# A change to a kernel

A Trainium2 kernel in raw Bass. Each change is traced through the code before it is run; then its result is given, and at the end why.

## The inputs

From the reference program:

~~~python
kernel_name = 'mk_adaln_attn_ffn_d1_seqx_r4_bd2cd5'
~~~

The reference program's inputs, by name, type and shape:

~~~text
x: float32 [16, 256, 256]
itok_B_0_8: int32 [16]
itok_B_0_15: int32 [16]
L0_cond_W1: float32 [10, 256, 64]
L0_cond_b1: float32 [10, 64]
L0_cond_W2: float32 [10, 64, 256]
L0_cond_b2: float32 [10, 256]
L0_cond_gamma: float32 [10, 256]
L0_cond_beta: float32 [10, 256]
L0_attn_segment_pos: int32 [2, 512]
L0_attn_Wq: float32 [256, 256]
L0_attn_Wk: float32 [16, 256]
L0_attn_Wv: float32 [16, 256]
L0_attn_Wf: float32 [256, 256]
L0_attn_bf: float32 [256]
L0_cond2_fc1_w: float32 [1024, 256]
L0_cond2_fc1_b: float32 [1024]
L0_cond2_fc2_w: float32 [192, 1024]
L0_cond2_fc2_b: float32 [192]
L0_cond2_experts_w: float32 [16, 64, 1024]
L0_cond2_experts_b: float32 [16, 64]
L0_ffn_w1_w: float32 [1024, 256]
L0_ffn_w1_s: float32 [1024]
L0_ffn_w2_w: float32 [1024, 256]
L0_ffn_w2_s: float32 [1024]
L0_ffn_h1_w: float32 [1024, 1024]
L0_ffn_h1_s: float32 [1024]
L0_ffn_h2_w: float32 [1024, 1024]
L0_ffn_h2_s: float32 [1024]
L0_ffn_w3_w: float32 [256, 1024]
L0_ffn_w3_s: float32 [256]
~~~

## The kernel

This version passes the check below. Parts that the changes do not touch are left out, as marked.

~~~python
from contextlib import ExitStack
import numpy as np
import concourse.bass as bass
from concourse import mybir
F32 = mybir.dt.float32
F32R = mybir.dt.float32r
BF16 = mybir.dt.bfloat16
I32 = mybir.dt.int32
U16 = mybir.dt.uint16
ALU = mybir.AluOpType
ACT = mybir.ActivationFunctionType
AX = mybir.AxisListType
P = 128
B, T, D = 16, 256, 256
KD = D // P
NT = T // P
TOK = B * T
L, A = 10, 64
NH, HD = 16, 16
NP = NH // 2
SLOT = 64
MAX_ROW = 3 * HD
SLOTS = 3
V_ROWS = ((MAX_ROW + 2, 14), (SLOT + MAX_ROW + 2, 2))
HID = 1024
KH = HID // P
# ... lines 27 to 30 left out
HEAD = 1
# ... lines 32 to 49 left out
OP_RING = 3
# ... lines 51 to 65 left out
FIRST_BANKS = (4, 5, 6, 7, 4, 5, 0, 1)
# ... lines 67 to 72 left out
def build(nc, x_t, x_tok, lang, expert, cond_w1, cond_w2, cond_vec, w_q, w_kv, w_f, b_f, ident_d, mask_d, key_row_d,
          fc1_w, fc1_b, fc2_w, fc2_b, exp_w, exp_b, ffn_d, hid_d, ffn_s, out_t):
    ctx = ExitStack()
    with ctx:
        def sb(name, shape, dt=F32, where=ctx):
            return where.enter_context(nc.sbuf_tensor(name, shape, dt))
        def sem(name):
            return ctx.enter_context(nc.semaphore(name))
        banks = [ctx.enter_context(nc.psum_tensor(f"bank{i}", [P, 512], F32)) for i in range(8)]
        ring, side, max_bank, score_bank = banks[0:2], banks[2:4], banks[4:6], banks[6:8]
# ... lines 83 to 107 left out
        for name in """
                sp_settled pool_settled dve_settled raw_loaded const_loaded ffn_copied ffn_loaded const_made ident_made row_made
                front_loaded hidden_mm hidden_out adapted_mm u_out norm_t_mm norm_t_out q_mm q_hi q_low q_moved kv_mm keys_hi keys_out kv_out v_t_mm values_out
# ... lines 111 to 117 stand in the diff
                comb_made comb_checked comb_stored low_step bits_max bits_summed flag_ready
                yc_loaded yc_hi yc_split resid2_loaded sil_ready prod_ready in_mm h_mm w3_part out_mm
# ... lines 120 to 128 left out
        one = ExitStack()
        fc1_raw = sb("fc1_raw", [P, KD, HID], F32, one)
        xt = sb("xt", [P, KD, T], F32, one)
        xtok = sb("xtok", [P, NT, D], F32, one)
        w1c = sb("w1c", [P, KD, P], F32, one)
        w2c = sb("w2c", [A + 1, D], F32, one)
        vec = sb("vec", [P, 5], F32, one)
        wq = sb("wq", [P, KD, D], F32, one)
        wkv = sb("wkv", [P, KD, P], F32, one)
        h_t = sb("h_t", [A + 1, T], F32, one)
        u = sb("u", [P, NT, D], F32, one)
        stats = sb("stats", [P, NT, 6], F32, one)
        moments = sb("moments", [P, NT, 2], F32, one)
        veps = sb("veps", [P, NT], F32, one)
        half = sb("half", [P, NT], F32, one)
        rstd = sb("rstd", [P, NT], F32, one)
        norm = sb("norm", [P, NT, D], F32, one)
# ... lines 146 to 154 left out
        neg_max = sb("neg_max", [P, NT, NP, 2], F32, one)
        m2 = sb("m2", [P, NT, 2, 2, NP], F32, one)
# ... lines 157 to 164 left out
        wf = sb("wf", [P, KD, D], F32, one)
        bf = sb("bf", [P, KD], F32, one)
# ... lines 167 to 174 stand in the diff
        comb = [sb("comb0", [P, 8, HALF], F32, one), comb1]
        one.close()
# ... lines 177 to 204 left out
        def is_first(n):
            return isinstance(n, int) and n == 0
        def all_iterations(eng, iteration):
            iteration(-1, 2, True, True, False, False)
            iteration(0, 0, True, True, True, False)
            with eng.Fori(0, (B - 4) // SLOTS) as third:
                for step in (1, 2, 3):
                    iteration(SLOTS * third + step, step % SLOTS, True, True, True, True)
# ... lines 213 to 215 left out
        def settle(eng, name):
            eng.sem_inc(s[name], 1)
# ... lines 218 to 223 stand in the diff
                sp.dma_start(xt[:, :, :], x_t[:, :, bass.ds(n * T, T)]).then_inc(s["front_loaded"], 16)
                if is_first(n):
# ... lines 226 to 231 stand in the diff
                    settle(sp, "sp_settled")
                sp.dma_start(xtok[:, :, :], x_tok[bass.ds(n, 1)].rearrange("a p t d -> p (a t) d")).then_inc(s["front_loaded"], 16)
                sp.dma_start(vec[:, :], cond_vec[bass.ds(l, 1)].rearrange("a p c -> p (a c)")).then_inc(s["front_loaded"], 16)
            def load_resid(b):
# ... lines 236 to 241 stand in the diff
                for i, part in enumerate((q_high, q_rest, q_high)):
                    for par in range(2):
                        row = SLOT * par + HD * i
                        sp.dma_start(q_t[slot][row:row + HD, :, :].bitcast(F32), part[:, par, :].bitcast(F32)).then_inc(s["q_moved"], 16)
            def move_maxima(n, slot):
                sp.wait_ge(s["max_t_out"], n + 1)
                settle(sp, "sp_settled")
# ... lines 249 to 252 left out
            def store_x1(b):
                sp.wait_ge(s["x1_out"], HEAD + KD * (b + 1))
                sp.dma_start(x1_scratch[:, :, bass.ds(b * T, T)], x1[:, :, :]).then_inc(s["x1_stored"], 16)
# ... lines 256 to 297 left out
            sp.dma_start(ident[:, :], ident_d).then_inc(s["const_loaded"], 16)
            sp.dma_start(wq[:, :, :], w_q).then_inc(s["const_loaded"], 16)
            sp.dma_start(wkv[:, :, :], w_kv).then_inc(s["const_loaded"], 16)
            sp.dma_start(wf[:, :, :], w_f).then_inc(s["const_loaded"], 16)
            sp.dma_start(bf[:, :], b_f).then_inc(s["const_loaded"], 16)
# ... lines 303 to 309 left out
            load_front(1)
            sp.wait_ge(s["const_made"], 1)
            move_queries(0, 0)
            load_front(2)
            sp.wait_ge(s["const_made"], 3)
            move_queries(1, 1)
            move_maxima(0, 0)
            load_front(3)
# ... lines 318 to 321 left out
                sp.dma_start(comb[c][:, A21, :], hid_d[c, :, 3, :]).then_inc(comb_loaded[c % 2], 16)
            store_ffn()
# ... lines 324 to 330 stand in the diff
                    move_maxima(b + 1, (step + 1) % SLOTS)
# ... lines 332 to 337 stand in the diff
            move_maxima(B - 2, (B - 2) % SLOTS)
            sp.wait_ge(s["fc1_split"], KD)
            sp.dma_start(fc2_raw[:, :, :], fc2_w).then_inc(s["fc2_loaded"], 16)
# ... lines 341 to 346 stand in the diff
            ids = expert_ids(0)
            sp.wait_ge(s["adapted_mm"], B)
# ... lines 349 to 361 stand in the diff
                load_x(t + 1)
                ids = expert_ids(t + 1)
# ... lines 364 to 393 left out
        def _(pool):
            for name in HEAD_STARTED:
                pool.sem_inc(s[name], HEAD)
            nc.gpsimd.memset(q_t[0][:, :, :].bitcast(F32), 0.0).then_inc(s["const_made"], 1)
# ... lines 398 to 407 stand in the diff
            nc.gpsimd.tensor_copy(ident_b[:, :], ident[:, :]).then_inc(s["ident_made"], 1)
            def rstd_of(n):
                pool.wait_ge(s["veps_ready"], n + 1)
                if is_first(n):
                    pool.wait_ge(s["const_made"], 2)
                nc.gpsimd.tensor_tensor(rstd[:, :], veps[:, :], half[:, :], ALU.pow).then_inc(s["rstd_ready"], 1)
            def causal(b, f):
                pool.wait_ge(s["exp_done"], UNITS * b + 2 * f + 2)
                settle(pool, "pool_settled")
# ... lines 417 to 421 left out
            def iteration(b, slot, front, maxima, softmax, tail):
                last_front, last_maxima = front and isinstance(b, int) and b == B - 3, maxima and not front
                if softmax:
                    causal(b, 0)
                    causal(b, 1)
                if front:
# ... lines 428 to 430 left out
                elif last_maxima:
                    combine(0, 3)
                if softmax:
# ... lines 434 to 480 left out
        def _(act):
            def hidden(n):
                act.wait_ge(s["hidden_mm"], n + 1)
                nc.scalar.activation(h_t[0:A, :], side[0][0:A, 0:T], ACT.Relu, bias=vec[0:A, 4:5]).then_inc(s["hidden_out"], 1)
            def affine(n):
                act.wait_ge(s["norm_t_mm"], n + 1)
                for k in range(KD):
                    last = nc.scalar.activation(norm_t[:, k, :], side[0][:, k * T:(k + 1) * T], ACT.Identity,
                                                bias=vec[:, 2 + k:3 + k], scale=vec[:, k:k + 1])
                last.then_inc(s["norm_t_out"], 1)
            def queries_high(n):
                act.wait_ge(s["q_mm"], n + 1)
                if not is_first(n):
                    act.wait_ge(s["q_moved"], 96 * n)
                nc.scalar.activation(q_high[:, :, :], ring[0][:, :].rearrange("p (a t) -> p a t", a=2), ACT.Copy, scale=QSCALE).then_inc(s["q_hi"], 1)
            def keys_high(n, slot):
                act.wait_ge(s["kv_mm"], n + 1)
                nc.scalar.activation(kv[:, :], ring[1][:, 0:T], ACT.Copy).then_inc(s["kv_out"], 1)
# ... lines 499 to 502 left out
            def exponential(b, u):
                act.wait_ge(s["score_mm"], UNITS * b + u + 1)
                f, par = u // 2, u % 2
                first = score_fill(f)[0]
# ... lines 507 to 519 stand in the diff
                    act.wait_ge(s["maxima_moved"], 64 * n)
                nc.scalar.activation(m_t[:, :], max_bank[1][0:4 * NP, 0:T], ACT.Copy).then_inc(s["max_t_out"], 1)
            def iteration(b, slot, front, maxima, softmax, tail):
                if front:
                    hidden(b + 2)
                if tail:
                    products_out(b - 1, False)
                    products_out(b - 1, True)
                if softmax and not maxima:
                    act.wait_ge(s["maxima_moved"], 64 * B)
                    store_chunk(0)
                if softmax:
                    for u in range(0, 6):
                        exponential(b, u)
                if front:
# ... lines 535 to 543 stand in the diff
                if softmax:
                    exponential(b, 8)
                if front:
                    keys_high(b + 2, (slot + 2) % SLOTS)
                if softmax:
# ... lines 549 to 551 left out
                if maxima:
                    maxima_out(b + 1)
                if maxima and not front:
# ... lines 555 to 568 left out
            def check_chunk(c):
# ... lines 570 to 574 left out
                nc.scalar.activation(junk[:, :], low_halves(comb[c % 2][:, 0:STORED, :].rearrange("p s c -> p (s c)")), ACT.Copy,
                                     accum_out=low_sums[:, c:c + 1]).then_inc(s["comb_checked"], 1)
            def check_piece(t):
                act.wait_ge(s["comb_checked"], t + 2)
                nc.scalar.activation(junk[:, 0:PIECE], low_halves(ffn_w[:, t * PIECE:(t + 1) * PIECE]), ACT.Copy,
# ... lines 580 to 588 left out
            def cond2_tile(t):
                for m in range(KH):
                    if t == 0 and m == 0:
# ... lines 592 to 599 stand in the diff
                    if m >= 2:
                        act.wait_ge(s["act_ready"], HEAD + KH * t + m - 1)
                    elif t:
                        act.wait_ge(s["act_ready"], HEAD + KH * t)
                    bank = banks[m % 6 if t else FIRST_BANKS[m]]
                    nc.scalar.activation(g_raw[:, m % 2, :], bank[:, :], ACT.Gelu, bias=fc1_bias[:, m:m + 1]).then_inc(s["raw_ready"], 1)
# ... lines 606 to 612 left out
            act.wait_ge(s["raw_ready"], KH * TILES)
            act.sem_inc(s["phase2_over"], 1)
            act.wait_ge(s["phase2_over"], 4)
            def high(pair, o, k):
# ... lines 617 to 622 left out
                elif pair:
# ... lines 624 to 649 left out
                nc.scalar.activation(op_hi[:, o % OP_RING, k], x_blk[:, operand_home(o), k], ACT.Copy).then_inc(s["op_hi"], 1)
            def y_high(t):
                act.wait_ge(s["yc_loaded"], 16 * (t + 1))
                act.wait_ge(s["in_mm"], 2 * KH * (t - 1))
                nc.scalar.activation(yc_hi[:, t % 2], yc[:, :, :], ACT.Copy).then_inc(s["yc_hi"], 1)
# ... lines 655 to 660 left out
            def hidden_layer(pair, layer):
                run, at, o = 2 * pair + layer, HOMES[layer], PRODUCTS * layer
                sc = (SC_H1, SC_H2)[layer]
                def first_product(m):
                    act.wait_ge(s["h_mm"], KB * (PRODUCTS * run + P1) + m + 1)
                    act.wait_ge(s["c12_ready"], HEAD + KB * run)
                    nc.scalar.activation(u2[:, m, :], banks[m][:, :], ACT.Copy).then_inc(s["p1_out"], 1)
# ... lines 668 to 718 left out
        def _(dve):
            def add_adapted(n):
                dve.wait_ge(s["adapted_mm"], n + 1)
                nc.vector.tensor_tensor(u[:, :, :], side[1][:, :].rearrange("p (t d) -> p t d", t=NT), xtok[:, :, :], ALU.add).then_inc(s["u_out"], 1)
                dve.wait_ge(s["u_out"], n + 1)
                for t in range(NT):
                    nc.vector.bn_stats(stats[:, t, :], u[:, t, :]).then_inc(s["stats_ready"], 1)
                dve.wait_ge(s["stats_ready"], NT * (n + 1))
                settle(dve, "dve_settled")
                for t in range(NT):
                    nc.vector.bn_aggr(moments[:, t, :], stats[:, t, :]).then_inc(s["moments_ready"], 1)
                dve.wait_ge(s["moments_ready"], NT * (n + 1))
                nc.vector.tensor_scalar(veps[:, :], moments[:, :, 1], EPS, None, ALU.add).then_inc(s["veps_ready"], 1)
            def normalise(n):
                dve.wait_ge(s["rstd_ready"], n + 1)
                for t in range(NT):
                    nc.vector.tensor_scalar(norm[:, t, :], u[:, t, :], moments[:, t, 0:1], rstd[:, t:t + 1],
                                            ALU.subtract, ALU.mult).then_inc(s["norm_ready"], 1)
            def keys_low(n, slot):
                dve.wait_ge(s["keys_hi"], 2 * (n + 1))
                for par, rows in enumerate((slice(32, 64), slice(96, 128))):
                    nc.vector.tensor_tensor(keys[slot][rows, par, :], kv[rows, :], keys[slot][rows, par, :].bitcast(F32),
                                            ALU.subtract).then_inc(s["keys_out"], 1)
            def queries_low(n):
                dve.wait_ge(s["q_hi"], n + 1)
                nc.vector.scalar_tensor_tensor(out=q_rest[:, :, :], in0=ring[0][:, :].rearrange("p (a t) -> p a t", a=2), scalar=QSCALE,
                                               in1=q_high[:, :, :].bitcast(F32), op0=ALU.mult, op1=ALU.subtract).then_inc(s["q_low"], 1)
# ... lines 746 to 752 stand in the diff
                    at += rows
            def maximum(n, u):
                dve.wait_ge(s["max_mm"], UNITS * n + u + 1)
                t, first, pairs = max_unit(u)
                nc.vector.tensor_reduce(neg_max[:, t, first:first + pairs, :].rearrange("p c a -> p (c a)"),
                                        max_bank[u % 2][:, :].rearrange("p (c k) -> p c k", c=2 * pairs),
                                        AX.X, ALU.max, negate=True).then_inc(s["max_out"], 1)
# ... lines 760 to 764 left out
            def split_maxima(b):
                dve.wait_ge(s["max_out"], UNITS * (b + 1))
                nm = neg_max[:, :, :, :].rearrange("p t c a -> p t a c")
# ... lines 768 to 786 stand in the diff
                    split_fc1(b + 1)
                if maxima:
                    maximum(b + 1, 0)
                    maximum(b + 1, 1)
                if front:
                    add_adapted(b + 2)
                elif maxima:
                    split_x(0)
                else:
                    split_fc2b()
                    split_fc2a()
# ... lines 798 to 823 stand in the diff
                    split_maxima(b + 1)
                if front:
                    values_of(b + 2, (slot + 2) % SLOTS)
                if tail:
                    add_residual(b - 1)
# ... lines 829 to 841 left out
            def split_x(t):
                dve.wait_ge(s["xa_loaded"], 16 * (t + 1))
                if not is_first(t):
# ... lines 845 to 852 left out
            normalise(0)
            queries_low(0)
            keys_low(0, 0)
# ... lines 856 to 871 left out
            def cond2_tile(t, more):
                if not more:
                    fold_low()
                for m in range(KH):
                    dve.wait_ge(s["raw_ready"], KH * t + m + 1)
# ... lines 877 to 887 stand in the diff
                    dve.wait_ge(s["bits_summed"], 1)
# ... lines 889 to 891 left out
                if not is_first(t):
# ... lines 893 to 895 left out
                dve.wait_ge(s["unit_mm"], HEAD + (KH + KD) * t + KH + 2)
# ... lines 897 to 902 stand in the diff
            dve.wait_ge(s["y_ready"], HEAD + 3 * TILES)
# ... lines 904 to 910 left out
            def gated(pair, half, m):
# ... lines 912 to 915 left out
                nc.vector.scalar_tensor_tensor(out=x_blk[:, block, m % KB], in0=banks[(2 * m + 1) % 8][:, :], scalar=SC_W2[:, m:m + 1],
                                               in1=sil[:, m % 2, :], op0=ALU.mult, op1=ALU.mult).then_inc(s["prod_ready"], 1)
# ... lines 918 to 966 left out
            for pair in range(PAIRS):
# ... lines 968 to 984 left out
                for half in range(2):
                    if pair or half:
                        dve.wait_ge(s["out_stored"], HEAD + 16 * (2 * pair + half))
                    for m in range(KD):
                        dve.wait_ge(s["out_mm"], KD * (2 * pair + half) + m + 1)
                        nc.vector.scalar_tensor_tensor(out=outs[:, m, :], in0=banks[4 + 2 * half + m][:, :], scalar=SC_W3[:, m:m + 1], in1=resid2[:, half, m, :],
                                                       op0=ALU.mult, op1=ALU.add).then_inc(s["out_ready"], 1)
        @block.tensor
        def _(pe):
            mm = nc.tensor.matmul
            def adapter_in(n, tail):
# ... lines 996 to 1003 stand in the diff
            def adapter_out(n, tail):
                pe.wait_ge(s["hidden_out"], n + 1)
# ... lines 1006 to 1019 stand in the diff
                last.then_inc(s["norm_t_mm"], 1)
            def project_queries(n, tail):
                pe.wait_ge(s["norm_t_out"], n + 1)
                if tail:
                    pe.wait_ge(s["late_out"], n - 2)
                elif not is_first(n):
                    pe.wait_ge(s["q_low"], n)
                for m in range(KD):
                    for k in range(KD):
                        last = mm(ring[0][:, m * T:(m + 1) * T], wq[:, k, m * P:(m + 1) * P], norm_t[:, k, :], start=k == 0, stop=k == KD - 1)
                last.then_inc(s["q_mm"], 1)
            def project_keys(n, tail):
                if tail:
                    pe.wait_ge(s["early_out"], n - 2)
                elif not is_first(n):
                    pe.wait_ge(s["keys_out"], 2 * n)
                    pe.wait_ge(s["values_out"], 2 * n)
                for k in range(KD):
                    last = mm(ring[1][:, 0:T], wkv[:, k, :], norm_t[:, k, :], start=k == 0, stop=k == KD - 1)
                last.then_inc(s["kv_mm"], 1)
            def values_transposed(n):
                pe.wait_ge(s["kv_out"], n + 1)
                for t in range(NT):
                    last = nc.tensor.transpose(ring[1][:, T + t * P:T + (t + 1) * P], kv[:, t * P:(t + 1) * P], ident[:, :])
                last.then_inc(s["v_t_mm"], 1)
            def max_scores(n, slot, u):
                t, first, pairs = max_unit(u)
                dst = max_bank[u % 2]
                if u == 0:
                    pe.wait_ge(s["q_moved"], 96 * (n + 1))
                    pe.wait_ge(s["keys_out"], 2 * (n + 1))
                    if not is_first(n):
                        pe.wait_ge(s["max_out"], UNITS * n)
                elif u == 1 and not is_first(n):
                    pe.wait_ge(s["max_t_out"], n)
                elif u >= 2:
                    pe.wait_ge(s["max_out"], UNITS * n + u - 1)
                seen = P * (t + 1)
                for c in range(pairs):
                    mm(dst[:, 2 * c * seen:2 * (c + 1) * seen].rearrange("p (a k) -> p a k", a=2), q_t[slot][:, first + c, t * P:(t + 1) * P],
                       keys[slot][:, :, 0:seen], start=c == 0, stop=False)
                diag = dst[:, :].rearrange("p (h k) -> p h k", k=seen)[:, :, seen - P:seen]
                mm(diag, ident_b[:, :], mask[:, 0:2 * pairs, :], start=False, stop=True).then_inc(s["max_mm"], 1)
            def maxima_transposed(n):
                pe.wait_ge(s["m2_ready"], n + 1)
                for t in range(NT):
                    last = nc.tensor.transpose(max_bank[1][0:4 * NP, t * P:(t + 1) * P], m2[:, t].rearrange("p a i c -> p (a i c)"), ident[:, :])
                last.then_inc(s["max_t_mm"], 1)
            def scores(b, slot, u):
                if u == 0:
                    pe.wait_ge(s["maxima_moved"], 64 * (b + 1))
                if u >= 2 or not is_first(b):
                    pe.wait_ge(s["exp_done"], UNITS * b + u - 1)
                first, pairs, k0, q0 = score_fill(u // 2)
                par = u % 2
                mm(score_bank[par][:, :].rearrange("p (c t) -> p c t", c=pairs), keys[slot][:, par, k0:k0 + P], q_t[slot][:, first:first + pairs, q0:T],
                   start=True, stop=True).then_inc(s["score_mm"], 1)
            def products(b, slot, late, maxima):
                pe.wait_ge(s["masked"], FILLS * b + (6 if late else 3))
                if not maxima:
                    pe.wait_ge(s["late_out" if late else "early_out"], b)
                elif late:
# ... lines 1082 to 1086 left out
                for g in (2, 3) if late else (0, 1):
                    at = (g % 2) * T
                    for key_tile in range(NT):
                        for j in range(4):
                            c, par = j // 2, j % 2
                            rows = slice(32 * j, 32 * (j + 1))
                            if key_tile == 0:
                                last = mm(dst[rows, at:at + T], values[slot][:, 0, :], p0[:, g, par, c, :], start=True, stop=False)
                            else:
# ... lines 1096 to 1129 stand in the diff
                passes = [(w, v, k) for w, v in ((fc1_hi, xa_hi), (fc1_hi, xa_lo), (fc1_lo, xa_hi)) for k in range(KD)]
                for i, (w, v, k) in enumerate(passes):
                    last = mm(bank, w[:, k, cols], v[:, k, :], start=i == 0, stop=i == len(passes) - 1)
                last.then_inc(s["unit_mm"], 1)
            def first_tile(m):
                if m == 0:
                    pe.wait_ge(s["fc1_split"], KD)
                    pe.wait_ge(s["xa_split"], HEAD + 1)
                    pe.wait_ge(s["max_out"], UNITS * B)
                elif m == 1:
                    pe.wait_ge(s["max_t_out"], B)
                elif m in (2, 3):
                    pe.wait_ge(s["exp_done"], UNITS * B + m - 3)
                elif m in (4, 5):
                    pe.wait_ge(s["raw_ready"], m - 3)
                else:
                    pe.wait_ge(s["late_out" if m == 6 else "early_out"], B)
                hidden_tile(banks[FIRST_BANKS[m]][:, :], m)
            def iteration(b, slot, front, maxima, softmax, tail):
                ahead = (slot + 1) % SLOTS
                if front:
                    adapter_in(b + 2, tail)
                if tail:
                    products(b - 1, (slot + 2) % SLOTS, False, maxima)
                    products(b - 1, (slot + 2) % SLOTS, True, maxima)
                if front:
                    adapter_out(b + 2, tail)
                if maxima:
                    max_scores(b + 1, ahead, 0)
                    max_scores(b + 1, ahead, 1)
                if softmax and not maxima:
                    first_tile(0)
                    first_tile(1)
                if softmax:
                    scores(b, slot, 0)
                    scores(b, slot, 1)
                if maxima:
                    max_scores(b + 1, ahead, 2)
                    max_scores(b + 1, ahead, 3)
# ... lines 1169 to 1194 stand in the diff
                    scores(b, slot, 7)
                if front:
                    project_queries(b + 2, tail)
                if maxima:
                    max_scores(b + 1, ahead, 8)
                if softmax:
                    scores(b, slot, 8)
                if front:
                    project_keys(b + 2, tail)
                if maxima:
                    max_scores(b + 1, ahead, 9)
                if softmax:
# ... lines 1207 to 1218 stand in the diff
                    scores(b, slot, 11)
                if maxima:
                    maxima_transposed(b + 1)
            pe.wait_ge(s["row_made"], 2)
            adapter_in(0, False)
# ... lines 1224 to 1230 stand in the diff
            all_iterations(pe, iteration)
# ... lines 1232 to 1246 stand in the diff
                    for m in range(KH):
                        if m == 0:
                            pe.wait_ge(s["raw_ready"], KH * t)
                        elif m == 2:
                            pe.wait_ge(s["x1_out"], HEAD + KD * B)
                        elif m >= 6:
                            pe.wait_ge(s["raw_ready"], KH * t + m - 5)
                        hidden_tile(banks[m % 6][:, :], m)
                if not more:
                    pe.wait_ge(s["raw_ready"], KH * t + 3)
                    pe.wait_ge(s["bits_max"], 1)
# ... lines 1258 to 1263 stand in the diff
                        last = mm(banks[6][:, :], w[:, k, :], v(k), start=k == 0 and i == 0, stop=k == KH - 1 and i == 2)
                last.then_inc(s["unit_mm"], 1)
                pe.wait_ge(s["expert_split"], HEAD + BT * (t + 1))
                for j in range(BT):
                    for k in range(KH):
                        for i, (w, v) in enumerate(((fc2b_hi, g_hi), (fc2b_hi, g_lo), (fc2b_lo, g_hi))):
                            last = mm(banks[7][:, j * T:(j + 1) * T], w[:, k, j, :], v(k)[:, j * T:(j + 1) * T],
# ... lines 1271 to 1276 stand in the diff
            pe.wait_ge(s["flag_ready"], 1)
            pe.sem_inc(s["phase2_over"], 1)
            def ffn(dt):
# ... lines 1280 to 1283 left out
                def unit(bank, at, m, half):
                    for k in range(KD):
                        for v in (yc_hi, yc_lo):
                            last = mm(bank, w_at(at, k, HID, m), read(v[:, half, k, :]), start=k == 0 and v is yc_hi, stop=k == KD - 1 and v is yc_lo)
                    last.then_inc(s["in_mm"], 1)
                def product(pair, layer, i):
# ... lines 1290 to 1293 left out
                    for m, k in order:
                        if k == 0:
# ... lines 1296 to 1300 left out
                            elif i == P2:
# ... lines 1302 to 1321 left out
                        for v in (op_hi, op_lo):
                            last = mm(banks[first_bank + m][:, :], w, read(v[:, q % OP_RING, k, :]),
                                      start=k == 0 and v is op_hi and i not in (P2, P3), stop=k == KB - 1 and v is op_lo, skip_group_check=i in (P2, P3))
                        if k == KB - 1:
                            last.then_inc(s["h_mm"], 1)
                def last_layer(pair, half):
                    for n in range(KH):
# ... lines 1329 to 1331 left out
                        for m in range(KD):
                            for v in (op_hi, op_lo):
                                last = mm(banks[4 + 2 * half + m][:, :], w_at(W3_AT, k, D, m), read(v[:, o % OP_RING, n % KB, :]),
                                          start=n == 0 and v is op_hi, stop=n == KH - 1 and v is op_lo)
                            if n == KH - 1:
                                last.then_inc(s["out_mm"], 1)
                            elif n == KB - 1 and m == KD - 1:
                                last.then_inc(s["w3_part"], 1)
# ... lines 1340 to 1367 left out
def tiles(a):
    a = np.ascontiguousarray(a)
    return np.ascontiguousarray(a.reshape(-1, P, a.shape[-1]).transpose(1, 0, 2))
def kernel(**inputs):
# ... lines 1372 to 1378 left out
    a["x_t"] = tiles(x.reshape(TOK, D).T)
    a["x_tok"] = x.reshape(B, NT, P, D).transpose(0, 2, 1, 3)
    a["lang"] = g["itok_B_0_8"].reshape(1, B)
    a["expert"] = g["itok_B_0_15"].reshape(1, B)
    a["cond_w1"] = g["L0_cond_W1"].reshape(L, KD, P, A).transpose(0, 2, 1, 3)
    a["cond_w2"] = np.concatenate([g["L0_cond_W2"], g["L0_cond_b2"][:, None, :]], 1)
    vec = z((L, P, 5), np.float32)
    vec[:, :, 0:2] = g["L0_cond_gamma"].reshape(L, KD, P).transpose(0, 2, 1)
    vec[:, :, 2:4] = g["L0_cond_beta"].reshape(L, KD, P).transpose(0, 2, 1)
    vec[:, 0:A, 4] = g["L0_cond_b1"]
    a["cond_vec"] = vec
    a["w_q"] = tiles(g["L0_attn_Wq"].T.reshape(D, NP, 2, HD).transpose(0, 2, 3, 1).reshape(D, D))
    w_kv = z((D, P), np.float32)
    for at in (0, 16, 32, 64, 80, 96):
        w_kv[:, at:at + HD] = g["L0_attn_Wk"].T
    at = 0
    for row, rows in V_ROWS:
# ... lines 1396 to 1402 stand in the diff
    a["mask_d"] = np.broadcast_to(np.where(k > q, -1e30, 0.0), (P, 4, P)).astype(ml_dtypes.bfloat16)
    key_row = z((P, 4), np.float32)
# ... lines 1405 to 1408 left out
    a["fc1_w"] = tiles(g["L0_cond2_fc1_w"].T)
    a["fc1_b"] = g["L0_cond2_fc1_b"].reshape(KH, P).T
    a["fc2_w"] = tiles(g["L0_cond2_fc2_w"].T)
    fc2_b = z((2, P, 1), np.float32)
    fc2_b.reshape(-1)[0:SHARED] = g["L0_cond2_fc2_b"]
    a["fc2_b"] = fc2_b
    a["exp_w"] = g["L0_cond2_experts_w"].reshape(E, PART, KH, P).transpose(0, 3, 2, 1)
    a["exp_b"] = g["L0_cond2_experts_b"].reshape(E, PART, 1)
    a["ffn_d"] = np.concatenate([tiles(g[f"L0_ffn_{n}_w"].T).reshape(P, -1) for n in ("w1", "w2", "w3")], 1)
    hid = np.stack([g[f"L0_ffn_{n}_w"].T for n in ("h1", "h2")]).reshape(2, 2, KB, P, 2, HALF)
    a["hid_d"] = np.stack([hid[:, j, :, :, i] for i, j in ((0, 0), (0, 1), (1, 1), (1, 0))], 3).reshape(CHUNKS, P, 4, HALF)
    a["ffn_s"] = np.concatenate([g[f"L0_ffn_{n}_s"].reshape(-1, P).T for n in ("w1", "w2", "h1", "h2", "w3")], 1)
# ... lines 1421 to 1431 left out
~~~

## The check

Each version is built for the chip and then run in the instruction-level simulator with its race detector on. The run must end, and the outputs must be finite and agree with the reference within bounds. A version can fail by a data race, a semaphore race, a deadlock, NaN or inf, wrong values, a read of memory that it has not written, or a refusal by the build. The simulator fills memory that was never written with NaN and refuses most reads of bytes that still belong to an earlier tile. The race detector takes semaphore waits and drains, with what follows from them, as order. Queue order serves between TensorE's matmuls and transposes, except in the row-tile case below; on another engine it does not order a compute instruction's write after an earlier compute instruction's read, whatever the distance. It also counts as data races, when nothing orders them, two engines on one PSUM bank and 32-partition quadrant, reads included; two matmuls from different row tiles of one tiling mode into one bank and quadrant; and two Pool instructions in which different Q7 cores both read or both write the same 16 partitions, the cores being counted from each operand's start partition. A wait on an engine's compute instruction covers its earlier compute instructions. Most reads of SBUF or PSUM bytes last written under another tensor's name are refused, padding included.

## Change 1, to the kernel above

~~~diff
--- before.py
+++ after.py
@@ -111,7 +111,7 @@
                 stats_ready moments_ready veps_ready rstd_ready norm_ready
                 max_mm max_out m2_hi m2_ready max_t_mm max_t_out maxima_moved
                 score_mm exp_done masked early_mm early_out late_mm late_out
-                pv_t_mm recip_done att_out att_t_mm att_t_out proj_mm x1_out resid_loaded x1_stored
+                pv_moved recip_done att_out proj_mm x1_out resid_loaded x1_stored
                 phase2_over fc1_hi_made fc1_split fc2_loaded fc2_hi_made fc2_split
                 xa_loaded xa_hi xa_split expert_loaded expert_hi expert_split bias_loaded
                 unit_mm raw_ready hi_ready act_ready y_ready y_stored
@@ -167,8 +167,8 @@
         ident = sb("ident", [P, P], F32, one)
         values = [sb(f"values{i}", [P, NT, 32], F32, one) for i in range(SLOTS)]
         pv = sb("pv", [P, 4, T], F32, one)
-        recip = sb("recip", [P, NT, NH], F32, one)
-        att = sb("att", [P, NT, D], F32, one)
+        att = sb("att", [P, KD, T], F32, one)
+        sums = sb("sums", [P, KD, T], F32, one)
         att_t = sb("att_t", [P, KD, T], F32, one)
         resid = sb("resid", [P, KD, T], F32, one)
         x1 = sb("x1", [P, KD, T], F32, one)
@@ -218,6 +218,9 @@
         @block.sync
         def _(sp):
             def load_front(n):
+                l = load_inputs(n)
+                load_rest(n, l)
+            def load_inputs(n):
                 l = sp.value_load(lang[0:1, bass.ds(n, 1)], min_val=0, max_val=L - 1)
                 if not is_first(n):
                     sp.wait_ge(s["adapted_mm"], n)
@@ -226,6 +229,8 @@
                     sp.wait_ge(s["row_made"], 2)
                 sp.dma_start(w1c[:, :, 0:A], cond_w1[bass.ds(l, 1)].rearrange("a p k h -> p (a k) h")).then_inc(s["front_loaded"], 16)
                 sp.dma_start(w2c[:, :], cond_w2[bass.ds(l, 1)].rearrange("a p h -> p (a h)")).then_inc(s["front_loaded"], 16)
+                return l
+            def load_rest(n, l):
                 if not is_first(n):
                     sp.wait_ge(s["u_out"], n)
                     sp.wait_ge(s["norm_t_out"], n)
@@ -236,6 +241,14 @@
                 if not is_first(b):
                     sp.wait_ge(s["x1_out"], HEAD + KD * b)
                 sp.dma_start(resid[:, :, :], x_t[:, :, bass.ds(b * T, T)]).then_inc(s["resid_loaded"], 16)
+            def move_products(b):
+                sp.wait_ge(s["late_out"], b + 1)
+                sp.wait_ge(s["early_out"], b + 1)
+                settle(sp, "sp_settled")
+                for j in range(4):
+                    rows = slice(64 * (j % 2), 64 * (j % 2 + 1))
+                    sp.dma_start(att[rows, j // 2, :], pv[32 * j:32 * j + HD, :, :]).then_inc(s["pv_moved"], 16)
+                    sp.dma_start(sums[rows, j // 2, :], pv[32 * j + HD:32 * (j + 1), :, :]).then_inc(s["pv_moved"], 16)
             def move_queries(n, slot):
                 sp.wait_ge(s["q_low"], n + 1)
                 settle(sp, "sp_settled")
@@ -324,7 +337,9 @@
             with sp.Fori(0, (B - 4) // SLOTS) as third:
                 for step in (1, 2, 3):
                     b = SLOTS * third + step
-                    load_front(b + 3)
+                    l = load_inputs(b + 3)
+                    move_products(b - 1)
+                    load_rest(b + 3, l)
                     move_queries(b + 2, (step + 2) % SLOTS)
                     store_x1(b - 1)
                     load_resid(b)
@@ -332,6 +347,7 @@
             sp.wait_ge(s["x1_stored"], HEAD + 16 * BT)
             sp.dma_start(xa[:, :, :], x1_scratch[:, :, 0:TW]).then_inc(s["xa_loaded"], 16)
             load_ffn()
+            move_products(B - 4)
             move_queries(B - 1, (B - 1) % SLOTS)
             store_x1(B - 4)
             load_resid(B - 3)
@@ -341,6 +357,7 @@
             sp.dma_start(fc2_bias[:, 0:1], fc2_b[0]).then_inc(s["bias_loaded"], 16)
             for j in range(BT):
                 sp.dma_start(fc2_bias[0:SHARED - P, 1 + j:2 + j], fc2_b[1, 0:SHARED - P]).then_inc(s["bias_loaded"], 16)
+            move_products(B - 3)
             store_x1(B - 3)
             load_resid(B - 2)
             move_maxima(B - 1, (B - 1) % SLOTS)
@@ -349,13 +366,15 @@
             sp.wait_ge(s["u_out"], B)
             load_expert(0, ids)
             load_expert_bias(0, ids)
+            move_products(B - 2)
             store_x1(B - 2)
             load_resid(B - 1)
             load_x(1)
             ids = expert_ids(1)
-            store_x1(B - 1)
+            move_products(B - 1)
             load_expert(1, ids)
             store_y(0)
+            store_x1(B - 1)
             load_expert_bias(1, ids)
             sp.wait_ge(s["x1_stored"], HEAD + 16 * B)
             for t in range(1, TILES - 1):
@@ -398,10 +417,7 @@
             nc.gpsimd.memset(half[:, :], -0.5).then_inc(s["const_made"], 1)
             nc.gpsimd.memset(q_t[1][:, :, :].bitcast(F32), 0.0).then_inc(s["const_made"], 1)
             for slot in range(SLOTS):
-                nc.gpsimd.memset(values[slot][:, :, :], 0.0).then_inc(s["const_made"], 1)
-            pool.wait_ge(s["const_made"], 3 + SLOTS)
-            for slot in range(SLOTS):
-                nc.gpsimd.memset(values[slot][:, :, HD:HD + 1], 1.0).then_inc(s["const_made"], 1)
+                nc.gpsimd.memset(values[slot][:, :, HD:2 * HD], 1.0).then_inc(s["const_made"], 1)
             nc.gpsimd.memset(q_t[2][:, :, :].bitcast(F32), 0.0).then_inc(s["const_made"], 1)
             nc.gpsimd.memset(ones[:, :], 1.0).then_inc(s["const_made"], 1)
             pool.wait_ge(s["const_loaded"], 112)
@@ -507,13 +523,12 @@
                 dst = p1[:, first // 4, par] if f in LATE else p0[:, first // 2, par]
                 nc.scalar.activation(dst.rearrange("p c t -> p (c t)"), score_bank[par][:, :], ACT.Exp).then_inc(s["exp_done"], 1)
             def products_out(b, late):
+                if not is_first(b):
+                    act.wait_ge(s["pv_moved"], 128 * b)
                 act.wait_ge(s["late_mm" if late else "early_mm"], b + 1)
                 g = 2 if late else 0
                 nc.scalar.activation(pv[:, g:g + 2, :], ring[0 if late else 1][:, :].rearrange("p (g t) -> p g t", g=2),
                                      ACT.Copy).then_inc(s["late_out" if late else "early_out"], 1)
-            def attention_out(b):
-                act.wait_ge(s["att_t_mm"], b + 1)
-                nc.scalar.activation(att_t[:, :, :], side[1][:, :].rearrange("p (k t) -> p k t", k=KD), ACT.Copy).then_inc(s["att_t_out"], 1)
             def maxima_out(n):
                 act.wait_ge(s["max_t_mm"], n + 1)
                 if not is_first(n):
@@ -535,9 +550,6 @@
                     affine(b + 2)
                 if softmax:
                     exponential(b, 6)
-                if tail:
-                    attention_out(b - 1)
-                if softmax:
                     exponential(b, 7)
                 if front:
                     queries_high(b + 2)
@@ -592,8 +604,6 @@
                         products_out(B - 1, False)
                     elif t == 0 and m == 2:
                         products_out(B - 1, True)
-                    elif t == 0 and m == 5:
-                        attention_out(B - 1)
                     if m == 3 and t + 2 < CHUNKS:
                         load_chunk(t + 2)
                     act.wait_ge(s["unit_mm"], HEAD + (KH + KD) * t + m + 1)
@@ -746,7 +756,7 @@
             def values_of(n, slot):
                 dve.wait_ge(s["v_t_mm"], n + 1)
                 if n in (0, 1, 2) if isinstance(n, int) else False:
-                    dve.wait_ge(s["const_made"], 3 + 2 * SLOTS)
+                    dve.wait_ge(s["const_made"], 3 + SLOTS)
                 src, at = ring[1][:, T:2 * T].rearrange("p (t c) -> p t c", t=NT), 0
                 for row, rows in V_ROWS:
                     nc.vector.tensor_copy(values[slot][:, :, at:at + rows], src[:, :, row:row + rows]).then_inc(s["values_out"], 1)
@@ -768,19 +778,19 @@
                 nc.vector.tensor_copy(m2[:, :, :, 0, :].bitcast(F32R), nm).then_inc(s["m2_hi"], 1)
                 dve.wait_ge(s["m2_hi"], b + 1)
                 nc.vector.tensor_tensor(m2[:, :, :, 1, :].bitcast(F32R), nm, m2[:, :, :, 0, :], ALU.subtract).then_inc(s["m2_ready"], 1)
-            def attention(b, t):
-                dve.wait_ge(s["pv_t_mm"], NT * b + t + 1)
-                o = side[t][:, :].rearrange("p (h c) -> p h c", h=NH)
-                nc.vector.reciprocal(recip[:, t, :], o[:, :, HD]).then_inc(s["recip_done"], 1)
-                dve.wait_ge(s["recip_done"], NT * b + t + 1)
-                nc.vector.tensor_tensor(att[:, t, :].rearrange("p (h c) -> p h c", h=NH), o[:, :, 0:HD],
-                                        recip[:, t, :].rearrange("p (h c) -> p h c", c=1).broadcast_to([P, NH, HD]), ALU.mult).then_inc(s["att_out"], 1)
+            def attention(b):
+                dve.wait_ge(s["pv_moved"], 128 * (b + 1))
+                nc.vector.reciprocal(sums[:, :, :], sums[:, :, :]).then_inc(s["recip_done"], 1)
+                dve.wait_ge(s["recip_done"], b + 1)
+                if not is_first(b):
+                    dve.wait_ge(s["proj_mm"], b)
+                nc.vector.tensor_tensor(att_t[:, :, :], att[:, :, :], sums[:, :, :], ALU.mult).then_inc(s["att_out"], 1)
             def add_residual(b):
                 dve.wait_ge(s["resid_loaded"], 16 * (b + 1))
                 dve.wait_ge(s["x1_stored"], HEAD + 16 * b)
                 dve.wait_ge(s["proj_mm"], b + 1)
                 for m in range(KD):
-                    nc.vector.scalar_tensor_tensor(out=x1[:, m, :], in0=side[0][:, m * T:(m + 1) * T], scalar=bf[:, m:m + 1], in1=resid[:, m, :],
+                    nc.vector.scalar_tensor_tensor(out=x1[:, m, :], in0=side[1][:, m * T:(m + 1) * T], scalar=bf[:, m:m + 1], in1=resid[:, m, :],
                                                    op0=ALU.add, op1=ALU.add).then_inc(s["x1_out"], 1)
             def iteration(b, slot, front, maxima, softmax, tail):
                 if not tail:
@@ -798,26 +808,22 @@
                 if maxima:
                     maximum(b + 1, 2)
                     maximum(b + 1, 3)
+                    maximum(b + 1, 4)
+                if front:
+                    normalise(b + 2)
+                if maxima:
+                    for u in range(5, 8):
+                        maximum(b + 1, u)
+                if front:
+                    queries_low(b + 2)
+                if maxima:
+                    maximum(b + 1, 8)
+                if front:
+                    keys_low(b + 2, (slot + 2) % SLOTS)
+                if maxima:
+                    maximum(b + 1, 9)
                 if tail:
-                    attention(b - 1, 0)
-                if maxima:
-                    maximum(b + 1, 4)
-                if tail:
-                    attention(b - 1, 1)
-                if maxima:
-                    maximum(b + 1, 5)
-                if front:
-                    normalise(b + 2)
-                if maxima:
-                    for u in range(6, 8):
-                        maximum(b + 1, u)
-                if front:
-                    queries_low(b + 2)
-                if maxima:
-                    for u in range(8, 10):
-                        maximum(b + 1, u)
-                if front:
-                    keys_low(b + 2, (slot + 2) % SLOTS)
+                    attention(b - 1)
                 if maxima:
                     maximum(b + 1, 10)
                     maximum(b + 1, 11)
@@ -877,11 +883,8 @@
                     nc.vector.tensor_copy(g_hi(m), g_raw[:, m % 2, :]).then_inc(s["hi_ready"], 1)
                     dve.wait_ge(s["hi_ready"], KH * t + m + 1)
                     nc.vector.tensor_tensor(g_lo(m), g_raw[:, m % 2, :], g_hi(m).bitcast(F32), ALU.subtract).then_inc(s["act_ready"], 1)
-                    if is_first(t) and m == 2:
-                        attention(B - 1, 0)
-                        attention(B - 1, 1)
-                    if is_first(t) and m == 5:
-                        add_residual(B - 1)
+                if is_first(t):
+                    attention(B - 1)
                 if more:
                     split_x(t + 1)
                 else:
@@ -897,6 +900,7 @@
                 for j in range(BT):
                     nc.vector.tensor_scalar(y[:, 1, j * T:(j + 1) * T], banks[7][:, j * T:(j + 1) * T], fc2_bias[:, 1 + j:2 + j], None, ALU.add).then_inc(s["y_ready"], 1)
             cond2_tile(0, True)
+            add_residual(B - 1)
             with dve.Fori(1, TILES - 1) as t:
                 cond2_tile(t, True)
             cond2_tile(TILES - 1, False)
@@ -996,8 +1000,6 @@
                 pe.wait_ge(s["front_loaded"], 80 * (n + 1))
                 if not is_first(n):
                     pe.wait_ge(s["norm_t_out"], n)
-                    if tail:
-                        pe.wait_ge(s["x1_out"], HEAD + KD * (n - 3))
                 for k in range(KD):
                     last = mm(side[0][:, 0:T], w1c[:, k, :], xt[:, k, :], start=k == 0, stop=k == KD - 1)
                 last.then_inc(s["hidden_mm"], 1)
@@ -1006,14 +1008,12 @@
                 if not is_first(n):
                     pe.wait_ge(s["u_out"], n)
                     if tail:
-                        pe.wait_ge(s["att_t_out"], n - 3)
+                        pe.wait_ge(s["x1_out"], HEAD + KD * (n - 3))
                 for t in range(NT):
                     last = mm(side[1][:, t * D:(t + 1) * D], h_t[:, t * P:(t + 1) * P], w2c[:, :], start=True, stop=True)
                 last.then_inc(s["adapted_mm"], 1)
-            def norm_transposed(n, tail):
+            def norm_transposed(n):
                 pe.wait_ge(s["norm_ready"], NT * (n + 1))
-                if tail:
-                    pe.wait_ge(s["att_out"], NT * (n - 3) + 1)
                 for k in range(KD):
                     for t in range(NT):
                         last = nc.tensor.transpose(side[0][:, k * T + t * P:k * T + (t + 1) * P], norm[:, t, k * P:(k + 1) * P], ident[:, :])
@@ -1096,34 +1096,15 @@
                                 last = mm(dst[rows, at + P:at + T], values[slot][:, 1, :], p1[:, g // 2, par, 2 * (g % 2) + c, :],
                                           start=False, stop=True)
                 last.then_inc(s["late_mm" if late else "early_mm"], 1)
-            def products_transposed(b, t, front):
-                if t == 0:
-                    pe.wait_ge(s["early_out"], b + 1)
-                    pe.wait_ge(s["late_out"], b + 1)
-                    if front:
-                        pe.wait_ge(s["hidden_out"], b + 4)
-                    else:
-                        pe.wait_ge(s["x1_out"], HEAD + KD * b)
-                elif front:
+            def project_out(b, front):
+                pe.wait_ge(s["att_out"], b + 1)
+                if front:
                     pe.wait_ge(s["u_out"], b + 4)
                 else:
-                    pe.wait_ge(s["att_t_out"], b)
-                for g in range(4):
-                    last = nc.tensor.transpose(side[t][:, g * P:(g + 1) * P], pv[:, g, t * P:(t + 1) * P], ident[:, :])
-                last.then_inc(s["pv_t_mm"], 1)
-            def attention_transposed(b):
-                pe.wait_ge(s["att_out"], NT * (b + 1))
-                for k in range(KD):
-                    for t in range(NT):
-                        last = nc.tensor.transpose(side[1][:, k * T + t * P:k * T + (t + 1) * P], att[:, t, k * P:(k + 1) * P], ident[:, :])
-                last.then_inc(s["att_t_mm"], 1)
-            def project_out(b, front):
-                pe.wait_ge(s["att_t_out"], b + 1)
-                if front:
-                    pe.wait_ge(s["norm_t_out"], b + 4)
+                    pe.wait_ge(s["x1_out"], HEAD + KD * b)
                 for m in range(KD):
                     for k in range(KD):
-                        last = mm(side[0][:, m * T:(m + 1) * T], wf[:, k, m * P:(m + 1) * P], att_t[:, k, :], start=k == 0, stop=k == KD - 1)
+                        last = mm(side[1][:, m * T:(m + 1) * T], wf[:, k, m * P:(m + 1) * P], att_t[:, k, :], start=k == 0, stop=k == KD - 1)
                 last.then_inc(s["proj_mm"], 1)
             def hidden_tile(bank, m):
                 cols = slice(m * P, (m + 1) * P)
@@ -1169,26 +1150,20 @@
                 if softmax:
                     scores(b, slot, 2)
                     scores(b, slot, 3)
-                if tail:
-                    products_transposed(b - 1, 0, front)
                 if maxima:
                     max_scores(b + 1, ahead, 4)
                 if softmax:
                     scores(b, slot, 4)
-                if tail:
-                    products_transposed(b - 1, 1, front)
                 if maxima:
                     max_scores(b + 1, ahead, 5)
                 if softmax:
                     scores(b, slot, 5)
                 if front:
-                    norm_transposed(b + 2, tail)
+                    norm_transposed(b + 2)
                 if maxima:
                     max_scores(b + 1, ahead, 6)
                 if softmax:
                     scores(b, slot, 6)
-                if tail:
-                    attention_transposed(b - 1)
                 if maxima:
                     max_scores(b + 1, ahead, 7)
                 if softmax:
@@ -1207,12 +1182,12 @@
                     scores(b, slot, 9)
                 if maxima:
                     max_scores(b + 1, ahead, 10)
+                if softmax:
+                    scores(b, slot, 10)
+                if maxima:
+                    max_scores(b + 1, ahead, 11)
                 if tail:
                     project_out(b - 1, front)
-                if softmax:
-                    scores(b, slot, 10)
-                if maxima:
-                    max_scores(b + 1, ahead, 11)
                 if front:
                     values_transposed(b + 2)
                 if softmax:
@@ -1224,7 +1199,7 @@
             adapter_out(0, False)
             pe.wait_ge(s["const_loaded"], 112)
             pe.wait_ge(s["ident_made"], 1)
-            norm_transposed(0, False)
+            norm_transposed(0)
             project_queries(0, False)
             project_keys(0, False)
             values_transposed(0)
@@ -1232,15 +1207,8 @@
             products(B - 1, 0, False, False)
             first_tile(2)
             products(B - 1, 0, True, False)
-            first_tile(3)
-            products_transposed(B - 1, 0, False)
-            products_transposed(B - 1, 1, False)
-            first_tile(4)
-            first_tile(5)
-            attention_transposed(B - 1)
-            first_tile(6)
-            project_out(B - 1, False)
-            first_tile(7)
+            for m in range(3, KH):
+                first_tile(m)
             def cond2_tile(t, more):
                 if not is_first(t):
                     pe.wait_ge(s["xa_split"], HEAD + t + 1)
@@ -1258,6 +1226,8 @@
                     mm(banks[2][0:1, 0:1], low_bits[:, :], ones[:, :], start=True, stop=True).then_inc(s["bits_summed"], 1)
                 pe.wait_ge(s["y_ready"], HEAD + (1 + BT) * t)
                 pe.wait_ge(s["fc2_split"], 1 + BT)
+                if is_first(t):
+                    pe.wait_ge(s["raw_ready"], FIRST_BANKS.index(7) + 1)
                 for k in range(KH):
                     pe.wait_ge(s["act_ready"], HEAD + KH * t + k + 1)
                     for i, (w, v) in enumerate(((fc2a_hi, g_hi), (fc2a_hi, g_lo), (fc2a_lo, g_hi))):
@@ -1271,6 +1241,7 @@
                                       start=k == 0 and i == 0, stop=k == KH - 1 and i == 2)
                 last.then_inc(s["unit_mm"], 1)
             cond2_tile(0, True)
+            project_out(B - 1, False)
             with pe.Fori(1, TILES - 1) as t:
                 cond2_tile(t, True)
             cond2_tile(TILES - 1, False)
@@ -1396,7 +1367,7 @@
         w_kv[:, row:row + rows] = g["L0_attn_Wv"].T[:, at:at + rows]
         at += rows
     a["w_kv"] = tiles(w_kv)
-    a["w_f"] = tiles(g["L0_attn_Wf"].T)
+    a["w_f"] = tiles(g["L0_attn_Wf"].T.reshape(4, 4, HD, D).transpose(1, 2, 0, 3).reshape(D, D))
     a["b_f"] = g["L0_attn_bf"].reshape(KD, P).T
     a["ident_d"] = np.eye(P, dtype=np.float32)
     q, k = np.arange(P)[:, None, None], np.arange(P)[None, None, :]
~~~

### Trace

1. Hunks in order.
- Semaphores: `pv_t_mm`, `att_t_mm`, `att_t_out` go; `pv_moved` comes.
- Buffers: `recip` (128 B a partition) goes, `sums` (2048 B) comes, `att` becomes `[P, KD, T]` at the same size.
- SP: `load_front` is split, `move_products` is added at every b, and `store_x1(B - 1)` moves behind `store_y(0)`.
- Pool: `values[..., HD:2*HD]` is set to 1, and the zero fill and a wait go.
- ACT: `products_out` waits on `pv_moved`; `attention_out` goes.
- DVE: `values_of` waits for 3+SLOTS; `attention(b)` runs on SBUF; `add_residual` reads side[1]; the iteration order changes; `attention(B-1)` and `add_residual(B-1)` move.
- PE: the pv and att transposes go, `project_out` writes side[1], waits change, and tile 0 gains a `raw_ready` wait.
- Host: `w_f` rows are permuted.

2. Does the layout match `w_f`? `products` puts c=j//2, par=j%2 of group g on rows 32j.., so the head is 2(2g+c)+par = 4g+j. The DMA source `pv[32j:32j+HD, :, :]` runs (i, g, t) over [16,4,256]; the destination is 64 rows of 256. Row 4i+g in half j%2 of block j//2 gives channel 64j+4i+g. The host reshapes to (g, j, i), transposes to (j, i, g): row 64j+4i+g. They agree.

3. Is the differing DMA shape legal? `move_queries` already copies `part[:, par, :]`, [128,256], into [16,8,256]. Here the roles swap, with 16384 elements on both sides. On each side dim 0 is the partitions, so no later dim steps partitions, which the Trainium skill's DMA page names as the mis-addressing case. Nothing printed forbids it.

4. Are `values` and `sums` fully written? `V_ROWS` gives 14+2 = 16 columns at 0..15, and the memset covers 16..31. Thus rows 32j+16..31 of pv all hold the sum. The eight DMAs fill both 64-row halves of both blocks in `att` and `sums`, so `reciprocal` finds no hole.

5. `const_made` count: q_t[0] 1, half 2, q_t[1] 3, values 4 to 6, q_t[2] 7, ones 8. DVE waits 6, covering the value memsets; `rstd_of` waits 2 and SP 1 and 3, all still right. q_t[2] is ordered without a count: the Pool sets `ident_made` after it, PE waits for that before `norm_transposed(0)`, and `q_low` follows. Lines 318 to 321 are left out; no guess is made about a wait there.

6. `pv_moved`: 8 DMAs × 16 = 128 per batch. Can increments of two batches mix? SP at step b issues `move_products(b-1)`, then `store_x1(b-1)` waits `x1_out` ≥ 1+2b. That needs `proj_mm` ≥ b, hence `att_out` ≥ b, hence `pv_moved` ≥ 128b. Only afterwards comes `move_products(b)`. The batches do not mix, and the same chain orders the overwrite of `att` and `sums` after DVE's reads. The tail keeps the pairs 12, 13, 14 in this order, and 15 follows `store_x1(14)`.

7. pv itself: `products_out(b)` waits 128b, so the DMAs reading batch b-1 have landed. `move_products(b)` waits both outs at b+1. With b=0 from the register expression the wait is for 0, which is harmless.

8. `att_t`: DVE's write waits `proj_mm` ≥ b, so the previous projection has read it; PE waits `att_out` ≥ b+1, one increment per batch. The in-place reciprocal and the multiply are separated by `recip_done`.

9. side[1] (bank 3). `adapter_out(b+2)` waits `x1_out` ≥ 1+2(b-1), so residual b-2 has been read; batch b-1's projection comes later in the iteration. `project_out(b-1, front)` waits `u_out` ≥ b+3, so `add_adapted(b+2)` has read the bank. For b=14 it waits `x1_out` ≥ 27 (residual 12), for b=15 ≥ 29, for batch 15 ≥ 31. Every reader is covered.

10. side[0] (bank 2) now serves only hidden and norm_t. `adapter_in` waits `norm_t_out` ≥ n, and `norm_transposed` follows `hidden_out` through `adapter_out`. The removed `x1_out` and `att_out` waits guarded accesses that no longer exist.

11. Ring banks: the removed transposes held PE waits on `early_out` and `late_out`. `project_queries` and `project_keys` wait for them at n-2 = b, and `products` without maxima waits for b. `products(13)` follows the projections of batch 15 under the hidden waits of lines 1082 to 1086, which the change leaves alone.

12. Cycle in iteration b? DVE attention(b-1) comes after maximum 9 and `keys_low`, whose PE and ACT parts are issued before `project_out`. It needs SP past `load_inputs(b+3)`, which asks `adapted_mm` ≥ b+3, early on PE. `max_scores` 11 needs maximum 9 only, which precedes attention. SP's earlier `move_maxima(b)` needs iteration b-1 only. In iteration 15, SP passes `adapted_mm` 16 and `u_out` 16, both met in iteration 13. No cycle shows.

13. Split load: `front_loaded` still gains 80 per n, and the next `load_inputs` waits `adapted_mm`, after PE's wait for the previous count. vec and xtok are still guarded by `norm_t_out` and `u_out`.

14. Tile 0. PE banks run 4,5,6,7,4,5,0,1. The unit pass writes bank 6 (gelu m=2) and bank 7 (m=3). Is `act_ready` for k=0 too early? The added wait `FIRST_BANKS.index(7) + 1` = 4 covers both reads. `first_tile(6)` and (7) wait `late_out` and `early_out` 16, which ACT gives by m=2.

15. Batch 15: DVE attention after the m loop needs `move_products(15)`; SP reaches it once `store_x1(14)` passes. PE finishes tile 0, then `project_out(15)`. DVE's `add_residual(15)` gives `x1_out` 33; SP has already run `store_y(0)`, which needs tile 0's y, written before that residual. Tile 1 touches bank 2 only after `x1_out` ≥ 33, and bank 3 afterwards. The later x loads wait `x1_stored` 1+256. The chain closes.

16. Space grows by 1920 B per partition; the total cannot be formed from the printed lines. `load_x`, `load_ffn` and `load_expert` are unseen but keep their order up to the moved store.

17. No fault was found. The riskiest new access is the DMA write into `att` and `sums` against DVE's read of the previous batch, closed by `sp.wait_ge(s["x1_out"], HEAD + KD * (b + 1))` in `store_x1`. The forecast is a pass, with the unseen space total and hidden waits as the remaining doubt.

Verdict before the run: it passes the check (chance of passing: 83 in 100).

### Result

The version passed the check. It also gave the right result on a Trainium2 chip.

## Why change 1 passed

A near version failed with a data race:

~~~text
PsumBankConflict: PSUM bank conflict (core 0): PE WRITE(bank6) and the earlier Activation READ(bank6) both use PSUM bank 6, partitions 0-31, and nothing orders them: the earlier instruction is Activation instruction #357 and engine PE is only synchronized with Activation instructions through #356.
Prior Instruction I-2098 : ACT Activation wait:S[act_ready]>=2 out=[dt.float32@g_raw_set:[[1024, 128], [1, 512]]] in=[dt.float32@bank6_set:[[512, 128], [1, 512]], dt.float32@fc1_bias_set+2:[[8, 128], [1, 1]], 1, 0] func=ActivationFunctionType.Gelu  update:S[raw_ready]++1
[cut]
~~~

From that version to this one:

~~~diff
--- before.py
+++ after.py
@@ -1227,4 +1227,6 @@
                 pe.wait_ge(s["y_ready"], HEAD + (1 + BT) * t)
                 pe.wait_ge(s["fc2_split"], 1 + BT)
+                if is_first(t):
+                    pe.wait_ge(s["raw_ready"], FIRST_BANKS.index(7) + 1)
                 for k in range(KH):
                     pe.wait_ge(s["act_ready"], HEAD + KH * t + k + 1)
~~~

The change removes `attention_out(B - 1)` from ACT's tile 0 and, with it, PE's wait on `att_t_out` in `project_out(B - 1, False)`. ACT had run that copy at `m == 5`, after the Gelu reads for m = 0 to 4, so the wait also ordered the reads of banks 6 and 7 (`FIRST_BANKS`, m = 2 and 3) before the unit pass wrote `banks[6]` and `banks[7]`. The wait on `att_out` in `attention_transposed(B - 1)`, also gone from before that pass, covered the read at m = 2 as well, since DVE ran `attention(B - 1, ...)` after its own `raw_ready` wait for m = 2.

Without the added wait, the last PE waits on ACT before that pass are `raw_ready` at 2 for m = 5, and `late_out` and `early_out` at 16. `products_out(B - 1, True)` stands just before the m = 2 Gelu. It is likely Activation #356, with the Gelu as #357: the message prints `S[act_ready]>=2`, which is `HEAD + m - 1` at m = 2. The k = 0 wait is also `act_ready` at 2, reached once DVE has processed m = 0, so it orders nothing about the read at m = 2.

The rule comes from the message, and the Trainium skill's PSUM page agrees: two engines on one bank and quadrant need an order, reads included. `pe.wait_ge(s["raw_ready"], FIRST_BANKS.index(7) + 1)` waits for 4, so the Gelu reads of both banks are done. Those are the only lines by which the two versions differ.

The trace in hindsight. The forecast was right. Step 14 decided it: it asked whether `act_ready` for k = 0 comes too early and closed that with the added wait of 4, covering bank 6 at m = 2 and bank 7 at m = 3. The near version's run confirms the bank 6 half. Bank 7 needed no new wait: its matmuls follow the whole bank 6 loop, whose last `act_ready` wait (`HEAD + KH`) is met only after DVE has waited for all eight `raw_ready` increments of tile 0. Step 17 ranked the DMA write into `att` and `sums` as the riskiest access, which the message does not touch. Steps 5, 11, 15 and 16 leaned on left-out lines: the hidden SP waits, the waits in `products`, the bodies of `load_x` and `store_y`, and the space total. The build, the simulator pass and the chip's right result settle these doubts for this version.

To carry over. When a change removes an engine's step together with the wait on it, list every earlier read on that engine which the wait also covered, here the Gelu reads of banks 6 and 7, and find another wait that covers each before the bank is written again.
